# A change to a kernel

A Trainium2 kernel in raw Bass. Each change is traced through the code before it is run; then its result is given, and at the end why.

## The inputs

From the reference program:

~~~python
kernel_name = 'mk_seq_preln_d1_jaxref_r4_a655c6'
~~~

The reference program's inputs, by name, type and shape:

~~~text
L0_attn_x: float32 [4, 512, 512]
L0_attn_Wq: float32 [512, 512]
L0_attn_bq: float32 [512]
L0_attn_Wk: float32 [512, 512]
L0_attn_bk: float32 [512]
L0_attn_Wv: float32 [512, 512]
L0_attn_bv: float32 [512]
L0_attn_Wbeta: float32 [512, 4]
L0_attn_bbeta: float32 [4]
L0_attn_Walpha: float32 [512, 4]
L0_attn_balpha: float32 [4]
L0_ffn_gate_W_packed: int32 [4096, 256]
L0_ffn_gate_scales: float32 [4096, 16]
L0_ffn_up_W_packed: int32 [4096, 256]
L0_ffn_up_scales: float32 [4096, 16]
L0_ffn_down_W_packed: int32 [512, 2048]
L0_ffn_down_scales: float32 [512, 128]
~~~

## The kernel

This version passes the check below. Parts that the changes do not touch are left out, as marked.

~~~python
from contextlib import ExitStack
import concourse.bass as bass
from concourse import mybir
F32 = mybir.dt.float32
F16 = mybir.dt.float16
I32 = mybir.dt.int32
ALU = mybir.AluOpType
ACT = mybir.ActivationFunctionType
NT = 16
NG = 8
NI = NG * 16
XS = 2.0 ** 9
QS = 2.0 ** 10
WS = 2.0 ** 8
IS = 2.0 ** -2
LS = 2.0 ** 8
CODE = WS * 2.0 ** 14
class Waits:
    def __init__(self, eng):
        self.eng, self.seen = eng, {}
    def wait_ge(self, sem, value):
        if self.seen.get(sem.name, 0) < value:
            self.eng.wait_ge(sem, value)
            self.seen[sem.name] = value
class Banks:
    def __init__(self, ring):
        self.ring, self.turn, self.freed = ring, 0, {bank: [] for bank in range(8)}
    def take(self, pe, *free):
        bank = self.ring[self.turn % len(self.ring)]
        self.turn += 1
        for sem, value in self.freed[bank]:
            pe.wait_ge(sem, value)
        self.freed[bank] = free
        return bank
# ... lines 35 to 37 left out
XP = [(0, 0), (1, 0), (0, 1)]
# ... lines 39 to 61 left out
COMBINED = {name: n + 1 for n, name in enumerate(("C11", "C22", "C12"))}
PIECES = {name: n + 1 for n, name in enumerate(("C22", "C21", "even"))}
def piece(m, name):
    return 16 + 3 * (m - 8) + PIECES[name]
def whole(i):
    return i + 1 if i < 16 else piece(i // 2, "C21" if i % 2 else "even")
def pair_base(kind, m, each):
    return each * (2 * (m - 8) + (kind == "up"))
# ... lines 70 to 81 left out
def block_kernel(nc, x, wqkv, bqk, bv, wab, bab, codes, scales, out, cla):
    with ExitStack() as ctx:
        def sb(name, shape, dt):
            return ctx.enter_context(nc.sbuf_tensor(name, shape, dt))
        def sem(name):
            return ctx.enter_context(nc.semaphore(name))
        X1 = sb("X1", [128, NT, 512], F32)
        XT = sb("XT", [128, 2, 4, NT * 128], F16)
# ... lines 90 to 94 left out
        tb = sb("tb", [128, 512], I32)
# ... lines 96 to 98 left out
        babb = sb("babb", [128, 8], F32)
        bqk_s = sb("bqk_s", [128, 8], F32)
        wab_f = sb("wab_f", [128, 4, 8], F32)
        wab_h = sb("wab_h", [128, 2, 4, 8], F16)
# ... lines 103 to 111 left out
        def two(ap):
            return ap.rearrange("p (s n) -> p s n", s=2)
# ... lines 114 to 128 left out
        raw, scl = [load[:, j, :] for j in (0, 2)], [load[:, j, :].bitcast(F32) for j in (1, 3)]
# ... lines 130 to 135 left out
        wf2 = two(bigC[:, :])
        TB = [REG[:, b % 2, b // 2, :].bitcast(F16).rearrange("p (a t k n) -> p a t k n", a=2, t=4, k=2)
              for b in range(4)]
        WR = [WR0, WR1]
        def sums_in(buf, at):
            return [buf[:, q // 2, at + 2 * (q % 2):at + 2 * (q % 2) + 2, :].bitcast(F32) for q in range(4)]
        R = [sums_in(WR1, 8), [two(REG[:, 1, 1, 512 * q:512 * q + 512]) for q in range(4)],
             sums_in(WR0, 4), sums_in(WR0, 8)]
        wq = WR1[:, :, :, :].rearrange("p a m n -> p (a m n)").rearrange("p (a k n) -> p a k n", a=2, k=4)
        qT = REG[:, 0, :, :].rearrange("p b (h t) -> p b h t", h=4)
        kT = REG[:, 1, :, :].rearrange("p b (h t) -> p b h t", h=4)
        flat = vv[:, :, :].rearrange("p a n -> p (a n)")
        stage = WR0[:, :, :, :].rearrange("p a m n -> p (a m n)").bitcast(F32)
        wsrc = [stage[:, 2048 * j:2048 * j + 2048].rearrange("p (k n) -> p k n", k=4) for j in range(3)]
        ihl_r = flat[:, 0:2048].bitcast(F16).rearrange("p (s a t) -> p s a t", s=4, a=2)
        PS = [ctx.enter_context(nc.psum_tensor(f"ps{i}", [128, 512], F32)) for i in range(8)]
        def h4(ap):
            return ap.rearrange("p (h t) -> p h t", h=4)
        def tiles(ap, odd):
            return ap.rearrange("p k (u e n) -> p k u e n", u=2, e=2)[:, :, :, odd, :]
        def flat4(ap):
            return ap.rearrange("p (k u n) -> p k u n", k=2, u=2)
        def small4(i, T):
            return sm[:, i, 4 * T:4 * T + 4]
        def slot(i):
            n, j = i // 4, i % 4
            if n == 2:
                return WR1[:, :, 4 + j, :]
            return ihl_r[:, j] if n >= 3 and n % 2 else ihl_s[:, j]
# ... lines 165 to 178 stand in the diff
        s_k0 = sem("s_k0")
        s_const, s_out = sem("s_const"), sem("s_out")
        s_chunk = [sem(f"s_chunk{k}") for k in range(2)]
        s_setup = sem("s_setup")
        s_stat = {tag: sem(f"s_stat_{tag}") for tag in ("n1", "n2")}
        s_rstd = {tag: sem(f"s_rstd_{tag}") for tag in ("n1", "n2")}
        s_xh = {tag: sem(f"s_xh_{tag}") for tag in ("n1", "n2")}
        s_turn = {tag: sem(f"s_turn_{tag}") for tag in ("n1", "n2")}
        s_hi = {tag: sem(f"s_hi_{tag}") for tag in ("n1", "n2")}
        s_lo = {tag: sem(f"s_lo_{tag}") for tag in ("n1", "n2")}
        s_logit, s_wabh, s_wab, s_wqh, s_wql = (sem(n) for n in ("s_logit", "s_wabh", "s_wab", "s_wqh", "s_wql"))
# ... lines 190 to 196 stand in the diff
        s_kw, s_attn, s_dl, s_yl, s_yg = (sem(n) for n in ("s_kw", "s_attn", "s_dl", "s_yl", "s_yg"))
        s_state, s_yla, s_x1 = (sem(n) for n in ("s_state", "s_yla", "s_x1"))
        s_gu = {kind: sem(f"s_mm_{kind}") for kind in ("gate", "up")}
        s_gelu, s_inter = sem("s_gelu"), sem("s_inter")
        s_ihi, s_ilov, s_ilop, s_dn, s_ev = (sem(n) for n in ("s_ihi", "s_ilov", "s_ilop", "s_dn", "s_ev"))
        s_dq, s_whi, s_wlo, s_wl1 = (sem(n) for n in ("s_dq", "s_whi", "s_wlo", "s_wl1"))
# ... lines 203 to 208 stand in the diff
            if kind == "k":
                return (s_qkv["k"], 4 * b + h - 3) if b else (s_k0, h + 1)
# ... lines 211 to 217 stand in the diff
        def _(eng):
            pe = Waits(eng)
            def turn(tag, T):
# ... lines 221 to 224 left out
                bank = bank_of[tag, T] = banks.take(pe, (s_lo[tag], T + 1))
                for kt in range(4):
                    if tag == "n2":
                        src = xh[:, s, 256 * (kt // 2) + kt % 2:256 * (kt // 2) + 256:2]
                    else:
                        src = xh[:, s, 128 * kt:128 * kt + 128]
                    t = eng.transpose(PS[bank][:, 128 * kt:128 * kt + 128], src, ident[:, :])
                t.then_inc(s_turn[tag], 1)
            def logits(T):
# ... lines 234 to 245 stand in the diff
                pe.wait_ge(s_hi["n1"], needed)
                pe.wait_ge(s_lo["n1"], needed)
                j = "qkv".index(kind)
                bank = bank_of[kind, b, h] = banks.take(pe, evicted(kind, b, h))
                n = 0
                for kt in range(4):
                    pe.wait_ge(s_wqh, WORDER[j] + kt + 1)
                    pe.wait_ge(s_wql, WORDER[j] + kt + 1)
                    for xp, wp in XP:
                        xs = XT[:, xp, kt, 512 * b:512 * b + 512]
                        if kind == "v":
                            lhs, rhs = xs[:, 128 * h:128 * h + 128], wq[:, wp, kt, 1024:1536]
# ... lines 258 to 260 left out
                        mm = eng.matmul(PS[bank][:, :], lhs, rhs, start=(n == 0), stop=(n == 11))
                        n += 1
                mm.then_inc(s_mm[kind], 1)
            def values(hs, then):
# ... lines 265 to 270 left out
                if len(hs) == 2:
                    for h in hs:
                        pe.wait_ge(s_hi["n1"], h + 1)
                        for kt in range(4):
                            pe.wait_ge(s_wqh, kt + 1)
# ... lines 276 to 280 left out
                    for kt in range(4):
                        pe.wait_ge(s_wql, kt + 1)
                        for h in hs:
                            mm = part(h, 0, 1, kt)
                            if kt == 3:
                                mm.then_inc(s_mm["v"], 1)
                else:
                    for h in hs:
# ... lines 289 to 294 left out
                        for kt in range(4):
                            mm = part(h, 1, 0, kt)
                        mm.then_inc(s_mm["v"], 1)
            def gates_sum():
# ... lines 299 to 301 left out
                for i, m in enumerate((upper, ones, lower)):
                    mm = eng.matmul(PS[4][:, 64 * i:64 * i + 64], m[:, :], sm[:, 0, :], start=True, stop=True)
                mm = eng.matmul(PS[4][0:64, 192:320], sm[:, 0, :], upper[:, :], start=True, stop=True)
# ... lines 305 to 312 left out
            def head(T):
# ... lines 314 to 327 left out
                for h in range(4):
                    mm = eng.matmul(PS[4][:, 128 * h:128 * h + 128], kT[:, b % 2, h, 128 * c:128 * c + 128],
                                    qT[:, b % 2, h, 128 * c:128 * c + 128], start=True, stop=True)
                mm.then_inc(s_S, 1)
            def mid(T):
                b, c = T // 4, T % 4
                pe.wait_ge(s_qkv["v"], T + 1)
                if c < 3:
                    dl = bank_of["dl", T] = banks.take(pe, (s_state, 3 * b + c + 1))
                    pe.wait_ge(s_kw, 3 * b + c + 1)
                    for h in range(4):
                        mm = eng.matmul(PS[dl][:, 128 * h:128 * h + 128], kwb[:, 128 * h:128 * h + 128],
# ... lines 340 to 343 left out
                for h in range(4):
                    mm = eng.matmul(PS[yl][:, 128 * h:128 * h + 128], att[:, 128 * h:128 * h + 128],
                                    vv[:, c, 128 * h:128 * h + 128], start=True, stop=True)
                mm.then_inc(s_yl, 1)
                if c >= 1:
                    yg = bank_of["yg", T] = banks.take(pe, (s_x1, 3 * b + c))
                    pe.wait_ge(s_state, 3 * b + c)
                    for h in range(4):
                        mm = eng.matmul(PS[yg][:, 128 * h:128 * h + 128], qT[:, b % 2, h, 128 * c:128 * c + 128],
# ... lines 353 to 360 left out
            def upgate(i):
                g, b, j = i // 16, (i % 16) // 4, i % 4
                buf = WR[g % 2]
# ... lines 364 to 374 left out
                for o, bank, kind in ((0, pg, "gate"), (4, pu, "up")):
# ... lines 376 to 379 left out
                    for kt in range(4):
                        for xp, wp in XP:
                            mm = eng.matmul(bank[:, :], buf[:, wp, o + kt, 128 * j:128 * j + 128],
# ... lines 383 to 385 left out
            def products(kind, m, n, tt):
                g, b, u = m // 8, m % 8 // 2, m % 2
                buf = WR[g % 2]
                e0, o0, t0 = 256 * u, 256 * u + 128, 512 * b
                base, k = (0, 6 * g) if kind == "gate" else (4, 6 * g + 2)
                if m == 8:
                    pe.wait_ge(s_inter, 15 if kind == "gate" else 16)
                    if kind == "up":
                        for sm0, value in (*banks.freed[0], *banks.freed[1]):
                            pe.wait_ge(sm0, value)
                elif kind == "gate":
                    pe.wait_ge(s_gelu, piece(m - 1, "C21"))
                else:
                    pe.wait_ge(s_inter, piece(m - 1, "C21"))
# ... lines 400 to 406 left out
                def toks(k, o):
                    return lambda xp, kt: XT[:, xp, k + kt, t0 + o:t0 + o + 256]
                def sums(t):
                    return lambda xp, kt: TB[b][:, xp, t, kt, :]
                def product(name, w, x):
                    first, n = name in ("P1", "P5", "P2"), 0
                    for kt in range(2):
                        for xp, wp in XP:
                            mm = eng.matmul(half_bank(kind, name), w(wp, kt), x(xp, kt),
                                            start=(first and n == 0), stop=(n == 5),
                                            skip_group_check=True)
                            n += 1
                    mm.then_inc(s_prod, 1)
                product("P1", left(0, e0), toks(0, 0))
# ... lines 421 to 427 stand in the diff
                product("P6", comb(0), sums(1))
                down(n, tt, (0, 1))
                pe.wait_ge(s_snap, pair_base(kind, m, 3) + 2)
                product("P7", comb(1), sums(2))
                down(n, tt, (3, 2))
                pe.wait_ge(s_snap, pair_base(kind, m, 3) + 3)
                product("P4", left(2, o0), sums(3))
                pe.wait_ge(s_comb, pair_base(kind, m, 3) + COMBINED["C22"])
                product("P3", comb(2), toks(2, 256))
            def down(n, tt, js=(0, 1, 2, 3)):
                g = n // 4
                buf = WR[g % 2]
                if js[0] == 0:
                    bank_of["dn", n, tt] = banks.take(pe, (s_ev, 4 * n + tt + 1))
                bank, end = bank_of["dn", n, tt], js[-1] if js[-1] != 1 else None
                for j in js:
                    ih = slot(4 * n + j)
                    weights(6 * g + 4 + j // 2, j % 2)
                    pe.wait_ge(*ilo(4 * n + j))
                    for p, (ip, wp) in enumerate(((0, 0), (0, 1), (1, 0))):
                        mm = eng.matmul(PS[bank][:, :], ih[:, ip, 128 * tt:128 * tt + 128], buf[:, wp, 8 + j, :],
# ... lines 449 to 454 stand in the diff
            pe.wait_ge(s_setup, 4)
            warm(19)
            turn("n1", 0)
            warm(3)
            turn("n1", 1)
            values([0, 1], lambda: turn("n1", 2))
            values([2], lambda: turn("n1", 3))
            values([3], lambda: None)
            for T in range(4, NT):
                if T in QKV_EARLY:
                    qkv(*QKV_EARLY[T])
                turn("n1", T)
# ... lines 467 to 474 left out
            for T in range(NT):
# ... lines 476 to 481 left out
                if T == 10:
                    for tt in range(4):
                        down(0, tt)
                if i >= 0:
# ... lines 486 to 488 left out
                    turn("n2", T - 1)
                    mid(T)
                else:
# ... lines 492 to 498 stand in the diff
                    turn("n2", NT - 1)
                    down(1, 2)
                    down(1, 3)
                if i == 12:
                    for tt in range(4):
                        down(2, tt)
            banks.ring = [6, 7]
            for m in range(8, NI // 2):
                n = m // 2 - 1
                products("gate", m, n, 2 * m % 4)
                products("up", m, n, 2 * m % 4 + 1)
            banks.ring = [6, 2, 3, 7]
# ... lines 511 to 520 stand in the diff
            def turn(tag, T):
                ac.wait_ge(s_turn[tag], T + 1)
                eng.copy(XT[:, 0, :, 128 * T:128 * T + 128], h4(PS[bank_of[tag, T]][:, :])).then_inc(s_hi[tag], 1)
            def weights_high(j, ks):
                for k in ks:
                    ac.wait_ge(s_wv[k] if j == 2 else s_w[j], 16)
                    eng.mul(wq[:, 0, k, 512 * j:512 * j + 512], wsrc[j][:, k, :], QS).then_inc(s_wqh, 1)
            def project(kind, b, h):
                if kind == "q":
                    ac.wait_ge(s_const, 64)
                    ac.wait_ge(s_mm["q"], 4 * b + h + 1)
                    eng.activation(qT[:, b % 2, h, :], PS[bank_of["q", b, h]][:, :], ACT.Identity,
                                   bias=bqk_s[:, h:h + 1], scale=1.0 / (XS * QS)).then_inc(s_qkv["q"], 1)
                elif kind == "k" and b == 0:
                    ac.wait_ge(s_const, 64)
                    ac.wait_ge(s_mm["k"], h + 1)
                    eng.activation(kT[:, 0, h, :], PS[bank_of["k", 0, h]][:, :], ACT.Identity,
                                   bias=bqk_s[:, 4 + h:5 + h], scale=1.0 / (XS * QS)).then_inc(s_k0, 1)
            def gates():
                ac.wait_ge(s_gatev, 3)
                eng.activation(sm[:, 0, :], sm[:, 0, :], ACT.Exp).then_inc(s_gatea, 1)
                eng.activation(sm[:, 1, :], sm[:, 1, :], ACT.Exp).then_inc(s_gatea, 1)
                ac.wait_ge(s_gatev, 8)
# ... lines 544 to 570 left out
            def gelu(i, pg, at=0):
                if i >= 2:
                    ac.wait_ge(*ilo(i - 2))
                eng.activation(fw[:, i % 2, at:at + pg.shape[1]], pg, ACT.Gelu_apprx_tanh, scale=GS).then_inc(s_gelu, 1)
            def inter_high(i):
                n = i // 4
                ac.wait_ge(s_inter, whole(i))
                before = {1: 0, 4: 1}[n] if n in (1, 4) else (n - 2 if n > 4 else -1)
                if before >= 0:
                    ac.wait_ge(s_dn, 4 * before + 4)
                if n == 2:
                    ac.wait_ge(s_mm["v"], NT)
                if n == 3:
                    ac.wait_ge(s_yl, NT)
                eng.copy(slot(i)[:, 0, :], fw[:, i % 2, :]).then_inc(s_ihi, 1)
            def act_tile(i):
                ac.wait_ge(s_gu["gate"], i + 1)
                gelu(i, pair(i)[0][:, :])
                inter_high(i)
            def dq_mul(k):
                g, buf = k // 6, WR[k // 6 % 2]
# ... lines 592 to 602 left out
            def dq_first(k):
                base, buf = k % 6 * 2, WR[k // 6 % 2]
# ... lines 605 to 609 left out
                else:
                    ac.wait_ge(s_dn, 16 * (k // 6 - 1))
                if k == 14:
                    ac.wait_ge(s_tlo, 12)
                eng.copy(tiles(buf[:, 0, base:base + 2, :], 0), tiles(wf[:, :, :], 0)).then_inc(s_whi, 1)
            def dq_second(k):
                base, buf = k % 6 * 2, WR[k // 6 % 2]
                for nib in range(2):
                    ac.wait_ge(s_dq, 6 * k + 5 + nib)
                    eng.copy(buf[:, 0, base + nib, :], wf2[:, nib, :]).then_inc(s_whi, 1)
# ... lines 620 to 624 left out
            def dq_sums(k, first=0, last=4):
                g, base = k // 6, k % 6 // 2 * 4
                kind = "up" if base else "gate"
# ... lines 628 to 630 left out
                parts = [(flat4(tS), high(1)), (a21, tiles(WR[g % 2][:, 0, base:base + 2, :], 1)), (a11, high(0)),
# ... lines 632 to 634 left out
                if k == 13:
                    ac.wait_ge(s_tlo, 12)
                for j in range(first, last):
                    ac.wait_ge(s_chain, 4 * (pair_count(k) - 1) + j + 1)
# ... lines 639 to 645 stand in the diff
                    eng.copy(TB[b][:, 0, t], R[b][q]).then_inc(s_thi, 1)
            def snapshot(kind, m, name):
                v = vals[kind]
                start = {"P1": v[:, 0, 0:256], "P6": v[:, 0, 256:512], "P7": v[:, 1, 256:512]}[name]
                if m == 8:
                    if kind == "gate":
                        ac.wait_ge(s_dq, 60)
# ... lines 653 to 655 left out
                else:
                    ac.wait_ge(s_gelu if kind == "gate" else s_inter, piece(m - 1, "even"))
                ac.wait_ge(s_prod, pair_base(kind, m, 7) + PRODUCT[name])
# ... lines 659 to 668 left out
            eng.mul(wab_h[:, 0, :, :], wab_f[:, :, :], QS).then_inc(s_wabh, 1)
# ... lines 670 to 680 left out
            dk = 0
            for T in range(NT):
# ... lines 683 to 688 left out
                if T >= APART:
                    act_tile(T - APART)
                if T >= 1:
                    turn("n2", T - 1)
# ... lines 693 to 710 stand in the diff
            act_tile(15)
            dk = 10
            for m in range(8, NI // 2):
                oo, ee = 2 * m + 1, 2 * m
                done, k = pair_base("gate", m, 3), 6 * (m // 8 + 1) + (1 if m % 8 == 4 else 3)
                paired = m % 8 in (4, 7)
                snapshot("gate", m, "P1")
                if m > 8:
                    inter_high(oo - 2)
                    inter_high(ee - 2)
                snapshot("gate", m, "P6")
                snapshot("gate", m, "P7")
                ac.wait_ge(s_comb, done + COMBINED["C22"])
# ... lines 724 to 741 stand in the diff
                if not paired and dk < 48:
                    dequant(dk)
                    dk += 1
            inter_high(NI - 1)
            inter_high(NI - 2)
        @block.vector
        def _(eng):
            dv = Waits(eng)
            def stats(tag, T):
# ... lines 751 to 755 left out
                eng.bn_stats(bst[:, s, :], X1[:, T, :]).then_inc(s_stat[tag], 1)
                dv.wait_ge(s_stat[tag], 2 * T + 1)
                eng.bn_aggr(mv[:, s, :], bst[:, s, :]).then_inc(s_stat[tag], 1)
            def apply(tag, T):
# ... lines 760 to 765 left out
                eng.tensor_scalar(xh[:, s, :], X1[:, T, :], mv[:, s, 0:1], rs[:, s, 1:2], ALU.subtract,
                                  ALU.mult).then_inc(s_xh[tag], 1)
            def turn_low(tag, T):
                hi, lo = (XT[:, a, :, 128 * T:128 * T + 128] for a in range(2))
                dv.wait_ge(s_hi[tag], T + 1)
                eng.tensor_tensor(lo, h4(PS[bank_of[tag, T]][:, :]), hi, ALU.subtract).then_inc(s_lo[tag], 1)
            def weights_low(j, ks):
                for k in ks:
# ... lines 774 to 776 left out
                    eng.scalar_tensor_tensor(lo, wsrc[j][:, k, :], QS, hi, ALU.mult, ALU.subtract).then_inc(s_wql, 1)
            def project(kind, b, h):
                f, done = 1.0 / (XS * QS), 4 * b + h + 1
                if kind == "v":
# ... lines 781 to 784 left out
                    eng.scalar_tensor_tensor(vv[:, h, :], PS[bank_of["v", b, h]][:, :], f, bvb[:, :], ALU.mult,
                                             ALU.add).then_inc(s_qkv["v"], 1)
                elif kind == "k" and b >= 1:
                    dv.wait_ge(s_const, 64)
                    dv.wait_ge(s_mm["k"], done)
                    eng.tensor_scalar(kT[:, b % 2, h, :], PS[bank_of["k", b, h]][:, :], f, bqk_s[:, 4 + h:5 + h],
                                      ALU.mult, ALU.add).then_inc(s_qkv["k"], 1)
            def S(i):
                return sm[:, i, :].rearrange("p (t h) -> p t h", h=4)
# ... lines 794 to 802 stand in the diff
                dv.wait_ge(s_gatea, 2)
                eng.tensor_scalar(sm[:, 0, :], sm[:, 0, :], 1.0, None, ALU.add).then_inc(s_gatev, 1)
                eng.tensor_scalar(sm[:, 2, :], sm[:, 1, :], 1.0, None, ALU.add).then_inc(s_gatev, 1)
                dv.wait_ge(s_gatev, 5)
                eng.reciprocal(sm[:, 0, :], sm[:, 0, :]).then_inc(s_gatev, 1)
                eng.tensor_scalar(sm[:, 3, :], sm[:, 2, :], -1.0, None, ALU.add).then_inc(s_gatev, 1)
                dv.wait_ge(s_gatev, 7)
                eng.tensor_scalar(sm[:, 0, :], sm[:, 0, :], 1e-6, None, ALU.add).then_inc(s_gatev, 1)
                eng.tensor_scalar(sm[:, 4, :], sm[:, 3, :], 0.0, None, ALU.is_equal).then_inc(s_gatev, 1)
                eng.tensor_scalar(sm[:, 3, :], sm[:, 3, :], 1e-9, None, ALU.max).then_inc(s_gatev, 1)
                dv.wait_ge(s_gatev, 10)
                eng.reciprocal(sm[:, 3, :], sm[:, 3, :]).then_inc(s_gatev, 1)
                dv.wait_ge(s_gatea, 4)
                dv.wait_ge(s_gatev, 11)
                eng.tensor_tensor(sm[:, 2, :], sm[:, 2, :], sm[:, 3, :], ALU.mult).then_inc(s_gatev, 1)
                dv.wait_ge(s_gatev, 12)
                eng.tensor_tensor(sm[:, 2, :], sm[:, 2, :], sm[:, 4, :], ALU.add).then_inc(s_gatev, 1)
                dv.wait_ge(s_gatev, 13)
                eng.tensor_tensor(sm[:, 2, :], sm[:, 2, :], sm[:, 1, :], ALU.mult).then_inc(s_gatev, 1)
                dv.wait_ge(s_gatev, 14)
                eng.scalar_tensor_tensor(S(5), zb, 0.0, S(2), ALU.max, ALU.add).then_inc(s_gatev, 1)
                dv.wait_ge(s_gatea, 6)
                eng.tensor_copy(cla_t, PS[4][0:64, 192:320]).then_inc(s_cla, 1)
                eng.tensor_copy(sm[:, 1, :], PS[4][:, 0:64]).then_inc(s_cla, 1)
                dv.wait_ge(s_gatev, 15)
                eng.tensor_tensor(sm[:, 8, :], sm[:, 8, :], sm[:, 5, :], ALU.mult).then_inc(s_gatev, 1)
# ... lines 829 to 846 left out
            def mid(T):
                b, c, s = T // 4, T % 4, T % 2
                if c < 3:
# ... lines 850 to 855 left out
                    else:
# ... lines 857 to 859 left out
                        for h in range(4):
                            hs = slice(128 * h, 128 * h + 128)
                            last = eng.scalar_tensor_tensor(
# ... lines 863 to 868 left out
                if c >= 1:
                    yg = PS[bank_of["yg", T]]
                    dv.wait_ge(s_yg, 3 * b + c)
                    for h in range(4):
                        hs = slice(128 * h, 128 * h + 128)
                        last = eng.scalar_tensor_tensor(
                            X1[:, T, hs], yg[:, hs], sm[:, CD, 4 * T + h:4 * T + h + 1], X1[:, T, hs],
                            ALU.mult, ALU.add)
                    last.then_inc(s_x1, 1)
                stats("n2", T)
            def inter(i, pu, done, at=0):
                w = fw[:, i % 2, at:at + pu.shape[1]]
                dv.wait_ge(s_gelu, done)
                eng.scalar_tensor_tensor(w, w, GS * IS, pu, ALU.mult, ALU.mult).then_inc(s_inter, 1)
            def inter_low(i):
                if not on_pool(i):
                    ih = slot(i)
                    dv.wait_ge(s_ihi, nth(i))
                    eng.tensor_tensor(ih[:, 1, :], fw[:, i % 2, :], ih[:, 0, :], ALU.subtract).then_inc(s_ilov, 1)
            def act_tile(i):
                dv.wait_ge(s_gu["up"], i + 1)
                inter(i, pair(i)[1][:, :], i + 1)
                inter_low(i)
            def gather(n, tt):
                T = 4 * (n % 4) + tt
                dv.wait_ge(s_dn, 4 * n + tt + 1)
                eng.scalar_tensor_tensor(X1[:, T, :], PS[bank_of["dn", n, tt]][:, :], 1.0 / (WS * IS), X1[:, T, :],
                                         ALU.mult, ALU.add).then_inc(s_ev, 1)
            def dq_bits(k):
                dq_magnitude(k)
                dq_sign(k)
            def dq_magnitude(k):
                s = place(k)
                dv.wait_ge(s_chunk[s], loaded(k))
# ... lines 903 to 916 stand in the diff
                dv.wait_ge(s_dq, 6 * k + 4)
                if paired and k % 2:
                    dv.wait_ge(s_wlo, wlo_count(k - 1, 0))
                    if k == 7:
                        dv.wait_ge(s_turn["n2"], NT)
                elif paired:
                    if k % 6 == 2:
                        dv.wait_ge(s_wsum, pair_count(k - 1))
                    else:
                        dv.wait_ge(s_wlo, wlo_count(k - 1, 1))
                for nib in range(2):
                    if not paired and k >= 1:
                        if k >= 6 and k % 6 == 4:
# ... lines 930 to 937 stand in the diff
                for n, (out, x, y) in list(enumerate(steps))[first:last]:
                    if n:
                        dv.wait_ge(s_T, 4 * b + n)
                    eng.tensor_tensor(R[b][out], R[b][x], R[b][y], ALU.subtract).then_inc(s_T, 1)
            def combine(kind, m, name):
                v, end = vals[kind], {"C11": "P2", "C22": "P5", "C12": "P3"}[name]
                c = {"C11": v[:, 0, 0:256], "C12": v[:, 0, 256:512], "C22": v[:, 1, 256:512]}[name]
                dv.wait_ge(s_snap, pair_base(kind, m, 3) + {"C11": 1, "C12": 2, "C22": 3}[name])
                dv.wait_ge(s_prod, pair_base(kind, m, 7) + PRODUCT[end])
                eng.tensor_tensor(c, c, half_bank(kind, end), ALU.add).then_inc(s_comb, 1)
# ... lines 948 to 984 left out
            dk = 0
            for T in range(NT):
# ... lines 987 to 996 left out
                if T == 10:
                    for tt in range(4):
                        gather(0, tt)
                if i >= 0:
                    act_tile(i)
                    if T >= 14:
                        gather(1, T - 14)
                    turn_low("n2", T - 1)
                    mid(T)
                else:
                    mid(T)
                    if T >= 1:
# ... lines 1009 to 1014 stand in the diff
            act_tile(10)
            dq_bits(7)
# ... lines 1017 to 1032 stand in the diff
            dk = 10
            for m in range(8, NI // 2):
                oo, ee, n = 2 * m + 1, 2 * m, m // 2 - 1
                if m > 8:
                    inter_low(oo - 2)
                    inter_low(ee - 2)
                    gather((m - 1) // 2 - 1, 2 * (m - 1) % 4 + 1)
# ... lines 1040 to 1079 stand in the diff
            def norm_scale(tag, T):
                s = T % 2
                pl.wait_ge(s_stat[tag], 2 * T + 2)
                eng.tensor_scalar(rs[:, s, 0:1], mv[:, s, 1:2], 1e-5, XS ** -2, ALU.add,
                                  ALU.mult).then_inc(s_rstd[tag], 1)
                pl.wait_ge(s_rstd[tag], 2 * T + 1)
                eng.tensor_tensor(rs[:, s, 1:2], rs[:, s, 0:1], half[:, 0:1], ALU.pow).then_inc(s_rstd[tag], 1)
            def gates():
                pl.wait_ge(s_gatea, 5)
                eng.tensor_scalar(lau_t[:, :], sm[:, 0, :], LS, None, ALU.mult).then_inc(s_gatep, 1)
                pl.wait_ge(s_gatep, 1)
                eng.tensor_tensor(la_h[:, 1, :], lau_t[:, :], la_h[:, 0, :], ALU.subtract).then_inc(s_gatep, 1)
            def decay_rows(T):
                pl.wait_ge(s_gatep, 2)
                pl.wait_ge(s_setup, 5)
                if T < 2:
                    for p in range(2):
                        last = eng.tensor_tensor(
                            h4(lau[:, T, p, :]), upper[:, :].unsqueeze(1).broadcast_to([128, 4, 128]),
                            la_h[:, p, 4 * T:4 * T + 4].unsqueeze(2).broadcast_to([128, 4, 128]), ALU.mult)
                    last.then_inc(s_lau, 1)
                else:
                    row = h4(rows[:, T % 2, :])
                    pl.wait_ge(s_rows[T % 2], 16 * (T // 2))
                    pl.wait_ge(s_cla, 2)
# ... lines 1105 to 1130 left out
            def inter_low(i):
                if on_pool(i):
                    ih = slot(i)
                    pl.wait_ge(s_ihi, nth(i))
                    eng.tensor_tensor(ih[:, 1, :], fw[:, i % 2, :], ih[:, 0, :], ALU.subtract).then_inc(s_ilop, 1)
            def dequant(k):
                base, buf = k % 6 * 2, WR[k // 6 % 2]
# ... lines 1138 to 1168 left out
            def dq_sums(k):
# ... lines 1170 to 1176 left out
                for j, (src, (hi, lo)) in enumerate(parts):
                    pl.wait_ge(s_shi, 4 * (pair_count(k) - 1) + j + 1)
                    last = eng.tensor_tensor(lo, src, hi, ALU.subtract)
                last.then_inc(s_wsum, 1)
            def token_sums(b):
                quad = [(0, 0), (0, 256), (2, 0), (2, 256)]
                pl.wait_ge(s_hi["n2"], 4 * b + 4)
                pl.wait_ge(s_lo["n2"], 4 * b + 4)
                if b == 0:
                    pl.wait_ge(s_mm["v"], NT)
                elif b == 1:
                    pl.wait_ge(s_attn, NT)
                elif b == 2:
                    pl.wait_ge(s_gu["up"], 16)
                else:
                    pl.wait_ge(s_dn, 16)
                for q, (k, o) in enumerate(quad):
                    hi, lo = (XT[:, a, k:k + 2, 512 * b + o:512 * b + o + 256] for a in range(2))
                    eng.tensor_tensor(R[b][q], hi, lo, ALU.add).then_inc(s_R, 1)
            def token_low(b):
                for t, q in enumerate((0, 3, 1, 2)):
                    pl.wait_ge(s_thi, 4 * b + t + 1)
                    eng.tensor_tensor(TB[b][:, 1, t], R[b][q], TB[b][:, 0, t], ALU.subtract).then_inc(s_tlo, 1)
# ... lines 1200 to 1210 left out
            eng.tensor_scalar(lower_h[:, :], lower[:, :], 1.0, None, ALU.mult).then_inc(s_setup, 1)
# ... lines 1212 to 1217 left out
            dk = 0
            for T in range(NT):
# ... lines 1220 to 1223 left out
                    decay_rows(T + 2)
                if T >= APART:
                    inter_low(T - APART)
# ... lines 1227 to 1257 stand in the diff
                    dq_sums(k)
# ... lines 1259 to 1264 stand in the diff
        def _(eng):
            sp = Waits(eng)
            xv = x.rearrange("(b i p) d -> b p i d", b=4, p=128)
            wv = wqkv.rearrange("(k p) n -> k p n", p=128)
            ov = out.rearrange("(t p) d -> t p d", p=128)
            def load_x(b):
                eng.dma_start(X1[:, 4 * b:4 * b + 4, :], xv[b]).then_inc(s_x[b], 16)
            def load_w(j):
                eng.dma_start(wsrc[j], wv[:, :, 512 * j:512 * j + 512].rearrange("k p n -> p k n")).then_inc(s_w[j], 16)
            def load_chunk(k):
                s = place(k)
                if k >= 2:
                    sp.wait_ge(s_dq, 6 * (k - 2 if k <= 10 else k - 1) + 6)
                eng.dma_start(raw[s], codes[k // 6, k % 6]).then_inc(s_chunk[s], 16)
                src = scales[k // 6, k % 6]
                rep = bass.AP(src.tensor, src.offset, [[512, 8], [0, 16], [1, 512]])
                eng.dma_start(scl[s], rep).then_inc(s_chunk[s], 16)
            def load_rows(T):
                if T >= 4:
                    sp.wait_ge(s_dec, T - 1)
                else:
                    sp.wait_ge(s_D, T - 1)
                eng.dma_start(rows[:, T % 2, :], cla[512 * T:512 * T + 512].unsqueeze(0).broadcast_to([128, 512])
                              ).then_inc(s_rows[T % 2], 16)
            for T in range(4):
                eng.dma_start(X1[:, T, :], xv[0, :, T, :]).then_inc(s_x[(0, 4, 5, 6)[T]], 16)
# ... lines 1291 to 1296 left out
            eng.dma_start(bvb[:, :], bv.broadcast_to([128, 512])).then_inc(s_const, 16)
            eng.dma_start(babb[:, :], bab.broadcast_to([128, 8])).then_inc(s_const, 16)
# ... lines 1299 to 1304 left out
            sp.wait_ge(s_cla, 1)
            eng.dma_start(cla.rearrange("(r c) -> r c", c=128), cla_t).then_inc(s_clout, 16)
            sp.wait_ge(s_clout, 16)
# ... lines 1308 to 1310 left out
            for T in range(NT):
                if 4 <= T + 3 < NT:
                    load_rows(T + 3)
                if T in DEQUANTED:
                    load_chunk(k)
# ... lines 1316 to 1325 stand in the diff
    from concourse.bass_utils import run_bass_kernel_spmd as run
    a = {k[3:]: np.asarray(v) for k, v in inputs.items()}
    n = np.arange(4096).reshape(16, 128, 2).transpose(0, 2, 1).reshape(-1)
# ... lines 1329 to 1354 left out
~~~

## The check

Each version is built for the chip and then run in the instruction-level simulator with its race detector on. The run must end, and the outputs must be finite and agree with the reference within bounds. A version can fail by a data race, a semaphore race, a deadlock, NaN or inf, wrong values, a read of memory that it has not written, or a refusal by the build. The simulator fills memory that was never written with NaN and refuses most reads of bytes that still belong to an earlier tile. The race detector takes semaphore waits and drains, with what follows from them, as order. Queue order serves between TensorE's matmuls and transposes, except in the row-tile case below; on another engine it does not order a compute instruction's write after an earlier compute instruction's read, whatever the distance. It also counts as data races, when nothing orders them, two engines on one PSUM bank and 32-partition quadrant, reads included; two matmuls from different row tiles of one tiling mode into one bank and quadrant; and two Pool instructions in which different Q7 cores both read or both write the same 16 partitions, the cores being counted from each operand's start partition. A wait on an engine's compute instruction covers its earlier compute instructions. Most reads of SBUF or PSUM bytes last written under another tensor's name are refused, padding included.

## Change 1, to the kernel above

~~~diff
--- before.py
+++ after.py
@@ -165,14 +165,17 @@
         def pair(i):
             return (PS[4], PS[5]) if i > 10 and i % 2 else (PS[2], PS[3])
         def half_bank(kind, name):
-            chain, side, last = (2, 3, 4) if kind == "gate" else (0, 1, 5)
+            chain, side, last = (2, 3, 4) if kind == "gate" else (0, 1, 4)
             bank = {"P1": chain, "P6": chain, "P7": chain, "P4": chain, "P5": side, "P3": side, "P2": last}[name]
             return PS[bank][:, 0:256]
         def place(k):
             return k % 2 if k < 10 else 0
         def loaded(k):
             return 32 * (k // 2 + 1 if k < 10 else k - 4)
-        u16 = tb[:, :].bitcast(F16)
+        def last_half(cut):
+            return PS[0 if cut.start else bank_of["dn", NI // 4 - 1, 3]][:, 0:256]
+        def codes_in(k):
+            return tb[:, :] if k < 6 else PS[7 if k < 10 else 5][:, :].bitcast(I32)
         s_x = [sem(f"s_in{b}") for b in range(7)]
         s_w = [sem(f"s_w{j}") for j in range(3)]
         s_wv = [sem(f"s_wv{k}") for k in range(4)]
@@ -190,7 +193,7 @@
         s_mm = {kind: sem(f"s_mm_{kind}") for kind in "qkv"}
         s_qkv = {kind: sem(f"s_{kind}") for kind in "qkv"}
         s_gatev, s_gatea, s_gatep, s_cum = (sem(n) for n in ("s_gatev", "s_gatea", "s_gatep", "s_cum"))
-        s_cla, s_clout = sem("s_cla"), sem("s_clout")
+        s_zhi, s_cla, s_clout = sem("s_zhi"), sem("s_cla"), sem("s_clout")
         s_rows = [sem(f"s_rows{s}") for s in range(2)]
         s_lau, s_D, s_dec, s_mask, s_decw = (sem(n) for n in ("s_lau", "s_D", "s_dec", "s_mask", "s_decw"))
         s_kn, s_S, s_ss, s_kscale = (sem(n) for n in ("s_kn", "s_S", "s_ss", "s_kscale"))
@@ -203,6 +206,7 @@
         s_chain, s_shi, s_wsum = (sem(n) for n in ("s_chain", "s_shi", "s_wsum"))
         s_R, s_T, s_thi, s_tlo = (sem(n) for n in ("s_R", "s_T", "s_thi", "s_tlo"))
         s_prod, s_snap, s_comb = sem("s_prod"), sem("s_snap"), sem("s_comb")
+        s_half, s_done = sem("s_half"), sem("s_done")
         def ilo(i):
             return (s_ilop if on_pool(i) else s_ilov), ILO[i]
         def evicted(kind, b, h):
@@ -211,7 +215,7 @@
             return s_qkv[kind], 4 * b + h + 1
         def x1(T):
             return (s_x1, 3 * (T // 4) + T % 4) if T % 4 else (s_yla, T + 1)
-        bank_of = {}
+        bank_of, freed7 = {}, []
         banks = Banks([0, 1, 5, 6, 7])
         block = ctx.enter_context(nc.Block())
         @block.tensor
@@ -234,12 +238,12 @@
                 pe.wait_ge(s_hi["n1"], T + 1)
                 pe.wait_ge(s_lo["n1"], T + 1)
                 pe.wait_ge(s_wab, 1)
-                n = 0
                 for kt in range(4):
-                    for xp, wp in XP:
-                        mm = eng.matmul(PS[4][:, 8 * T:8 * T + 8], XT[:, xp, kt, 128 * T:128 * T + 128],
-                                        wab_h[:, wp, kt, :], start=(n == 0), stop=(n == 11))
-                        n += 1
+                    xs = XT[:, :, kt, 128 * T:128 * T + 128]
+                    eng.matmul(PS[4][:, 16 * T:16 * T + 16], xs[:, 0, :], wab_h[:, :, kt, :], start=(kt == 0),
+                               stop=False)
+                    mm = eng.matmul(PS[4][:, 16 * T:16 * T + 8], xs[:, 1, :], wab_h[:, 0, kt, :], start=False,
+                                    stop=(kt == 3))
                 mm.then_inc(s_logit, 1)
             def qkv(kind, b, h):
                 needed = 4 * b + h + 1 if kind == "v" else 4 * b + 4
@@ -421,7 +425,11 @@
                 if m > 8:
                     pe.wait_ge(s_comb, pair_base(kind, m - 1, 3) + COMBINED["C12"])
                 product("P5", left(0, o0), sums(0))
-                if m == 8:
+                if kind == "up":
+                    pe.wait_ge(s_comb, pair_base("gate", m, 3) + COMBINED["C11"])
+                elif m > 8:
+                    pe.wait_ge(s_comb, pair_base("up", m - 1, 3) + COMBINED["C11"])
+                else:
                     pe.wait_ge(s_inter, 16)
                 product("P2", left(2, e0), toks(2, 0))
                 pe.wait_ge(s_snap, pair_base(kind, m, 3) + 1)
@@ -449,6 +457,22 @@
                                         start=(j == 0 and p == 0), stop=(j == end and p == 2))
                 if end is not None:
                     mm.then_inc(s_dn, 1)
+            def down_last(js):
+                n, tt = NI // 4 - 1, 3
+                if js[0] == 0:
+                    bank_of["dn", n, tt] = banks.take(pe)
+                    pe.wait_ge(s_inter, piece(NI // 2 - 1, "C21"))
+                buf = WR[n // 4 % 2]
+                for j in js:
+                    pe.wait_ge(*ilo(4 * n + j))
+                for cut in (slice(0, 256), slice(256, 512)):
+                    for j in js:
+                        ih = slot(4 * n + j)
+                        for p, (ip, wp) in enumerate(((0, 0), (0, 1), (1, 0))):
+                            mm = eng.matmul(last_half(cut), ih[:, ip, 128 * tt:128 * tt + 128], buf[:, wp, 8 + j, cut],
+                                            start=(j == 0 and p == 0), stop=(j == 2 and p == 2))
+                    if js[0]:
+                        mm.then_inc(s_dn if cut.start else s_half, 1)
             def warm(count):
                 for _ in range(count):
                     eng.transpose(PS[7][:, 0:128], ident[:, :], ident[:, :])
@@ -492,7 +516,10 @@
                     mid(T)
                     if T >= 1:
                         turn("n2", T - 1)
-            banks.ring = [0, 1, 6, 7]
+            freed7.extend(banks.freed[7])
+            banks.ring = [0, 1, 6]
+            banks.turn = 0
+            banks.freed[7] = [(s_dq, 60)]
             for i in range(NT - APART, 16):
                 upgate(i)
                 if i == 11:
@@ -511,10 +538,12 @@
             banks.turn = 0
             pe.wait_ge(s_gelu, piece(NI // 2 - 1, "C21"))
             pe.wait_ge(s_comb, pair_base("gate", NI // 2 - 1, 3) + COMBINED["C12"])
-            for tt in range(4):
+            for tt in range(3):
                 down(NI // 4 - 1, tt, (0, 1))
-            for tt in range(4):
+            down_last((0, 1))
+            for tt in range(3):
                 down(NI // 4 - 1, tt, (3, 2))
+            down_last((3, 2))
         @block.scalar
         def _(eng):
             ac = Waits(eng)
@@ -639,7 +668,7 @@
                     eng.copy(parts[j][1], parts[j][0]).then_inc(s_shi, 1)
             def token_sums(b, first=0, last=4):
                 ac.wait_ge(s_T, 4 * b + 4)
-                ac.wait_ge(s_yg, 12)
+                ac.wait_ge(s_yg, 9 if b == 0 else 12)
                 if b == 3:
                     ac.wait_ge(s_tlo, 8)
                 for t, q in list(enumerate((0, 3, 1, 2)))[first:last]:
@@ -693,18 +722,22 @@
                 if T in DEQUANTED:
                     dequant(dk)
                     dk += 1
+                if T == 14:
+                    token_sums(0)
             act_tile(10)
             dequant(6)
             act_tile(11)
             turn("n2", NT - 1)
             dequant(7)
-            token_sums(0)
             dq_sums(7, 0, 2)
             act_tile(12)
             dq_sums(7, 2, 4)
             dequant(8)
+            token_sums(1)
+            ac.wait_ge(s_gu["gate"], 14)
+            gelu(13, pair(13)[0][:, :])
             dequant(9)
-            act_tile(13)
+            inter_high(13)
             dq_sums(9, 0, 2)
             act_tile(14)
             dq_sums(9, 2, 4)
@@ -724,18 +757,18 @@
                 gelu(oo, vals["gate"][:, 1, 256:512], 256)
                 ac.wait_ge(s_prod, pair_base("gate", m, 7) + PRODUCT["P4"])
                 gelu(oo, half_bank("gate", "P4"))
-                if m in (9, 11, 13):
-                    token_sums((m - 7) // 2, 0, 2)
                 if paired and m < 56:
                     dq_sums(k, 0, 2)
                 snapshot("up", m, "P1")
                 ac.wait_ge(s_comb, done + COMBINED["C12"])
                 gelu(ee, vals["gate"][:, 0, :])
-                if m in (9, 11, 13):
-                    token_sums((m - 7) // 2, 2, 4)
+                if m in (10, 12):
+                    token_sums(m // 2 - 3, 0, 2)
                 if paired and m < 56:
                     dq_sums(k, 2, 3)
                 snapshot("up", m, "P6")
+                if m in (10, 12):
+                    token_sums(m // 2 - 3, 2, 4)
                 if paired and m < 56:
                     dq_sums(k, 3, 4)
                 snapshot("up", m, "P7")
@@ -794,9 +827,13 @@
             def gates():
                 za, zb = z[:, :, 0:4], z[:, :, 4:8]
                 dv.wait_ge(s_logit, NT)
+                both = PS[4][:, 0:256].rearrange("p (t a g) -> p t a g", a=2, g=8)
                 eng.scalar_tensor_tensor(
-                    z[:, :, :], PS[4][:, 0:128].rearrange("p (t g) -> p t g", g=8), 1.0 / (XS * QS),
-                    babb[:, :].unsqueeze(1).broadcast_to([128, NT, 8]), ALU.mult, ALU.add).then_inc(s_gatev, 1)
+                    z[:, :, :], both[:, :, 0, :], 1.0 / (XS * QS),
+                    babb[:, :].unsqueeze(1).broadcast_to([128, NT, 8]), ALU.mult, ALU.add).then_inc(s_zhi, 1)
+                dv.wait_ge(s_zhi, 1)
+                eng.scalar_tensor_tensor(z[:, :, :], both[:, :, 1, :], 1.0 / (XS * QS), z[:, :, :], ALU.mult,
+                                         ALU.add).then_inc(s_gatev, 1)
                 dv.wait_ge(s_gatev, 1)
                 eng.tensor_scalar(S(0), za, -1.0, 80.0, ALU.mult, ALU.min).then_inc(s_gatev, 1)
                 eng.scalar_tensor_tensor(S(1), zb, -1.0, zb, ALU.mult, ALU.min).then_inc(s_gatev, 1)
@@ -903,14 +940,17 @@
                 eng.scalar_tensor_tensor(raw[s], raw[s], 12, raw[s], ALU.logical_shift_left,
                                          ALU.bitwise_or).then_inc(s_dq, 1)
                 dv.wait_ge(s_dq, 6 * k + 1)
-                eng.tensor_scalar(tb[:, :], raw[s], 9, 0x0E000E00, ALU.logical_shift_left,
+                if k == 6:
+                    for sm7, value in freed7:
+                        dv.wait_ge(sm7, value)
+                eng.tensor_scalar(codes_in(k), raw[s], 9, 0x0E000E00, ALU.logical_shift_left,
                                   ALU.bitwise_and).then_inc(s_dq, 1)
             def dq_sign(k):
                 s = place(k)
                 eng.tensor_scalar(raw[s], raw[s], 12, -0x7FFF8000, ALU.logical_shift_left,
                                   ALU.bitwise_and).then_inc(s_dq, 1)
                 dv.wait_ge(s_dq, 6 * k + 3)
-                eng.tensor_tensor(tb[:, :], tb[:, :], raw[s], ALU.bitwise_or).then_inc(s_dq, 1)
+                eng.tensor_tensor(codes_in(k), codes_in(k), raw[s], ALU.bitwise_or).then_inc(s_dq, 1)
             def dq_finish(k):
                 s, paired = place(k), k >= 6 and k % 6 < 4
                 dst = wf2 if paired and k % 2 else wf
@@ -930,8 +970,8 @@
                             dv.wait_ge(s_wsum, pair_count(k - 1))
                         else:
                             dv.wait_ge(s_wlo, wlo_count(k - 1, nib))
-                    eng.scalar_tensor_tensor(dst[:, nib, :], u16[:, nib::2], CODE, scl[s], ALU.mult,
-                                             ALU.mult).then_inc(s_dq, 1)
+                    eng.scalar_tensor_tensor(dst[:, nib, :], codes_in(k).bitcast(F16)[:, nib::2], CODE, scl[s],
+                                             ALU.mult, ALU.mult).then_inc(s_dq, 1)
             def token_sums(b, first=0, last=4):
                 dv.wait_ge(s_R, 4 * b + 4)
                 steps = ((0, 1, 0), (1, 3, 1), (3, 3, 0), (2, 2, 3))
@@ -1009,6 +1049,8 @@
                         turn_low("n2", T - 1)
                 if T + 1 in DEQUANTED:
                     dq_bits(dk)
+                if T == 13:
+                    token_sums(0)
             dq_bits(6)
             apply("n2", NT - 1)
             dq_finish(6)
@@ -1017,16 +1059,17 @@
             act_tile(11)
             turn_low("n2", NT - 1)
             dq_finish(7)
-            token_sums(0)
             gather(1, 2)
             gather(1, 3)
             dq_bits(8)
             act_tile(12)
-            for tt in range(3):
-                gather(2, tt)
+            gather(2, 0)
+            gather(2, 1)
             dq_finish(8)
             dq_bits(9)
+            gather(2, 2)
             gather(2, 3)
+            token_sums(1)
             dq_finish(9)
             for i in range(13, 16):
                 act_tile(i)
@@ -1040,40 +1083,41 @@
                 done = pair_base("up", m, 3)
                 combine("gate", m, "C11")
                 bits = (m == 8 or m % 8 not in (0, 5)) and dk < 48
-                finish = m % 8 not in (4, 7) and dk < 48
-                if m in (9, 11, 13):
-                    token_sums((m - 7) // 2, 2, 4)
-                elif bits:
+                if bits:
                     dq_magnitude(dk)
                 combine("gate", m, "C22")
+                if m in (9, 11):
+                    token_sums(m // 2 - 2, 0, 2)
+                if m in (10, 12):
+                    token_sums(m // 2 - 3, 2, 4)
                 combine("gate", m, "C12")
                 gather(n, 2 * m % 4)
-                if bits and m in (9, 11, 13):
-                    dq_magnitude(dk)
                 if bits:
                     dq_sign(dk)
                 combine("up", m, "C11")
-                if finish and m >= 14:
+                if m % 8 not in (4, 7) and dk < 48:
                     dq_finish(dk)
+                    dk += 1
                 combine("up", m, "C22")
                 dv.wait_ge(s_comb, done + COMBINED["C22"])
                 inter(oo, vals["up"][:, 1, 256:512], piece(m, "C22"), 256)
                 dv.wait_ge(s_prod, pair_base("up", m, 7) + PRODUCT["P4"])
                 inter(oo, half_bank("up", "P4"), piece(m, "C21"))
-                if finish and m < 14:
-                    dq_finish(dk)
-                if finish:
-                    dk += 1
-                if m in (8, 10, 12):
-                    token_sums(m // 2 - 3, 0, 2)
                 combine("up", m, "C12")
                 dv.wait_ge(s_comb, done + COMBINED["C12"])
                 inter(ee, vals["up"][:, 0, :], piece(m, "even"))
             gather(NI // 4 - 2, 3)
             inter_low(NI - 1)
             inter_low(NI - 2)
-            for j in range(4):
+            for j in range(3):
                 gather(NI // 4 - 1, j)
+            for cut in (slice(0, 256), slice(256, 512)):
+                if cut.start:
+                    dv.wait_ge(s_dn, NI)
+                else:
+                    dv.wait_ge(s_half, 1)
+                eng.scalar_tensor_tensor(X1[:, NT - 1, cut], last_half(cut), 1.0 / (WS * IS), X1[:, NT - 1, cut],
+                                         ALU.mult, ALU.add).then_inc(s_ev if cut.start else s_done, 1)
         @block.gpsimd
         def _(eng):
             pl = Waits(eng)
@@ -1227,31 +1271,34 @@
                 if T in DEQUANTED:
                     dequant(dk)
                     dk += 1
+                if T == 13:
+                    token_sums(0)
+                if T == 15:
+                    token_low(0)
             norm_scale("n2", NT - 1)
-            token_sums(0)
             inter_low(10)
             dequant(6)
             dq_difference(7)
             dequant(7)
             dq_chain(7)
             dq_sums(7)
-            token_low(0)
+            token_sums(1)
             dequant(8)
             dq_difference(9)
             dequant(9)
             dq_chain(9)
             dq_sums(9)
-            token_sums(1)
+            token_low(1)
             dk = 10
             for m in range(8, NI // 2):
                 paired, k = m % 8 in (4, 7), 6 * (m // 8 + 1) + (1 if m % 8 == 4 else 3)
                 if m > 8:
                     inter_low(2 * m - 1)
                     inter_low(2 * m - 2)
-                if m in (9, 11, 13):
+                if m in (11, 13):
                     token_low((m - 7) // 2)
-                if m in (8, 10):
-                    token_sums({8: 2, 10: 3}[m])
+                if m == 8:
+                    token_sums(2)
                 if paired and m < 56:
                     dq_difference(k)
                     dq_chain(k)
@@ -1259,6 +1306,8 @@
                 elif not paired and dk < 48:
                     dequant(dk)
                     dk += 1
+                if m == 10:
+                    token_sums(3)
             inter_low(NI - 1)
             inter_low(NI - 2)
         @block.sync
@@ -1316,10 +1365,14 @@
                     k += 1
             for k in range(8, 48):
                 load_chunk(k)
-            for T in range(NT):
+            for T in range(NT - 1):
                 sp.wait_ge(s_ev, 4 * (NI // 4 - 4) + T + 1)
                 eng.dma_start(ov[T], X1[:, T, :]).then_inc(s_out, 16)
-            sp.wait_ge(s_out, 16 * NT)
+            sp.wait_ge(s_done, 1)
+            eng.dma_start(ov[NT - 1, :, 0:256], X1[:, NT - 1, 0:256]).then_inc(s_out, 16)
+            sp.wait_ge(s_ev, NI)
+            eng.dma_start(ov[NT - 1, :, 256:512], X1[:, NT - 1, 256:512]).then_inc(s_out, 16)
+            sp.wait_ge(s_out, 16 * NT + 16)
 def kernel(**inputs):
     import numpy as np
     import concourse.bacc as bacc
~~~

### Trace

1. Hunks in order.
- `half_bank`: the up `P2` moves from PS[5] to PS[4].
- `u16` goes; `last_half` (dn bank and PS[0]) and `codes_in` (tb for k<6, PS[7] for 6..9, PS[5] from 10) arrive.
- New semaphores `s_zhi`, `s_half`, `s_done`; new list `freed7`.
- `logits`: two matmuls per kt, 16 columns per T in PS[4].
- PE waits before `P2`; `down_last`; ring `[0, 1, 6]` with bank 7 held until `(s_dq, 60)`; a new tail.
- ACT: `token_sums(0)` waits `s_yg` 9 and runs at T=14; later sums move; `gelu(13)` is split from `inter_high(13)`.
- DVE: `gates` in two adds, dequantization through `codes_in`, moved sums, gathers and `dq_finish`, split last gather.
- Pool: moved sums and lows. SP: last tile stored in halves.

2. Shared bank 4 for both `P2`. Could the up product overwrite the gate's before it is read? PE waits `pair_base("gate", m, 3) + COMBINED["C11"]` first, and that combine reads the gate `P2`. The gate of m>8 waits for the up C11 of m-1. DVE issues C11, C22, C12 for gate and then up, so the counts match (m=8: 1..3, then 4..6). At m=8 the gate waits `s_inter` 16, which follows gelu(15) and inter(15), the last readers of PS[4] and PS[5]. Up C11 of m-1 sits behind `gather(n, 2*(m-1)%4)`, whose down PE issued inside gate m-1. No cycle.

3. PS[5] from k=10. DVE read PS[5] in `inter(15)`, and queue order does not protect a later DVE write. The first write is `dq_magnitude(10)` at m=8, after `combine("gate", 8, "C11")`, which waits `s_prod` for P2. PE issued that P2 after `s_inter` 16. That is an ordered chain. No later ring contains 5 and no `half_bank` names it, so DVE has the bank alone.

4. PS[7] for k=6..9. `freed7` is filled while the PE block is traced, before the vector block, as `bank_of` already is. `dq_magnitude(6)` waits on it before writing. Can that wait be for something DVE does later? The entries come from bank 7's last take inside the T loop (`s_ev` of dn(1,1)). The printed DVE work for them is in its own T loop, ahead of `dq_bits(6)`. With ring `[0, 1, 6]` PE leaves 7 alone. Ring `[6, 7]` then finds `(s_dq, 60)` = 6*9+6, the second `dq_finish(9)`. `dq_finish(9)` depends on nothing in the m loop, so PE is released.

5. Reuse of the codes buffer from one k to the next: `dq_finish(6)` makes `s_dq` 42; `dq_magnitude(7)` waits 43 before writing PS[7], which orders the write after the reads. The other k work alike. DVE writes are int32, a legal 4-byte PSUM write; the fp16 strided read is element-aligned, as the Trainium skill's PSUM page allows for reads. Each instruction has one PSUM tensor input: the OR takes codes and SBUF raw, the finish takes codes and SBUF scl.

6. Logits. For T=0, kt=0: columns 0:16 with start, moving operand `wab_h[:, :, 0, :]` (2×8=16), then columns 0:8 with start False. By the PSUM page the bits of those columns are set, so it adds. Columns 0:8 hold xh·wh + xl·wh, columns 8:16 hold xh·wl, the same three products as XP. The next T's start clears bits only, not finished data. T=15 ends at column 256, and `both` spans 0:256. The stop flag falls on the narrower matmul; every group is issued whole before the next start in that bank. Whether the builder tracks groups by exact slice, or objects to a 2×8 operand against 16 columns, no printed line says. `s_zhi` orders the second add after the first, and `s_gatev` still gets one increment, so later counts hold. `gates_sum` overwrites PS[4] after values derived from z.

7. `token_sums(0)` earlier. TB[0] = REG[:, 0, 0], the qT of even b; its last reader is the yg of T=11, the ninth `s_yg` (3*2+3). Wait 9 is exact, and PE's heads of b=2 come earlier on PE. R[0] lies in WR1 rows 8..11 under wq, and Pool waits `s_mm["v"]` 16. Could that wait stall DVE at T=13 for ever? The lines where PE issues v(3,3) are left out. `inter_high(8)` on ACT at T=14 already needs the same count, but that does not settle T=13. No printed line shows v(3,3) depending on DVE work after T=13. ACT at T=14 waits `s_T` 4, which DVE supplies at T=13. `token_low(0)` on Pool at T=15 follows `s_thi`.

8. `token_sums(1)`: Pool after `dq_sums(7)`, behind `s_attn` 16; DVE after `gather(2, 3)`; ACT after `dequant(8)`. Does `gather(2, 3)` come free? Takes after the reset are 0 (turn 15), 1, 6 (dn1), 0, 1, 6, 0 (dn2). down(2,3) waits the s_ev of gather(2,0), which DVE issues earlier; down(2,2) waits gather(1,3), also earlier. `dq_finish(8)` waits `s_wsum`, fed by ACT's `dq_sums(7, 2, 4)` after `act_tile(12)`, and DVE's `act_tile(12)` is before it. `gelu(13)` then precedes DVE's `act_tile(13)`, so `inter_high(13)` is satisfied.

9. Sums 2 and 3. Pool 2 at m=8 (`s_gu["up"]` 16), DVE halves at m=9 and 10, ACT at m=10, low at m=11, needed by products at m=12. Pool 3 at the end of m=10, behind `dequant(12)` and `s_dn` 16 (downs of m=8, 9); DVE at m=11 and 12, ACT at m=12, low at m=13, needed at m=14. DVE blocked at m=11 needs only `dequant(12)` and earlier work, whose finish it did at m=10. TB[3] covers R[1], and ACT waits `s_tlo` 8. ACT's k=13 and k=14 waits for `s_tlo` 12 are met by Pool at m=11.

10. Earlier `dq_finish` for m=8..13: at m=9, k=11 needs `dequant(10)` from the end of m=8; at m=13, k=14 needs Pool's `dq_sums(13)` of m=12. Both lie behind. Bits and finish alternate correctly over m=12/13 and 15/16.

11. Tail. Ring `[6, 2, 3, 7]`: tt 0..2 take 6, 2, 3, and `down_last` takes 7. Its second half goes to PS[0], after `s_inter` for m=63's C21, the last reader of the up `P4`. The missing `weights` calls were made by the tt=0..2 downs on the same rows. With js (3, 2) the stop falls on j=2, p=2. Cut 0 raises `s_half`, cut 1 brings `s_dn` to 128. DVE reads bank 7 while PE writes bank 0. `s_ev` ends at 127+1=128=NI; SP's first 15 stores need at most 127; `s_out` is 15*16+32=272=16*NT+16. The two X1 halves are disjoint.

12. No fault was found. The riskiest new access is DVE's write of PS[7] and PS[5]; `dv.wait_ge(sm7, value)`, `(s_dq, 60)` and the gate `P2` wait on `s_inter` 16 close it. What stays open is the builder's view of the narrower accumulating logits matmul and the unprinted place of v(3,3). The forecast is a pass.

Verdict before the run: it passes the check (chance of passing: 78 in 100).

### Result

The version passed the check. It also gave the right result on a Trainium2 chip.

## Why change 1 passed

A near version failed with a data race:

~~~text
PsumBankConflict: PSUM bank conflict (core 0): DVE READ(ps01) and the earlier PE WRITE(ps01) both use PSUM bank 0, partitions 0-31, and nothing orders them: the earlier instruction is PE instruction #1756 and engine DVE is only synchronized with PE instructions through #1732.
Prior Instruction I-2138 :  PE Matmult out=[dt.float32@ps01_set:[[1024, 128], [1, 256]]] in=[dt.float16@REG_set+768:[[16384, 128], [1, 256]], dt.float16@bigA_set+4864:[[6144, 128], [1, 128]]] start_tensor_calc=False stop_tensor_calc=True tile_size=(128, 128) tile_position=(0, 0)  update:S[s_prod]++1
[cut]
~~~

From that version to this one:

~~~diff
--- before.py
+++ after.py
@@ -149,7 +149,5 @@
         wsrc = [stage[:, 2048 * j:2048 * j + 2048].rearrange("p (k n) -> p k n", k=4) for j in range(3)]
         ihl_r = flat[:, 0:2048].bitcast(F16).rearrange("p (s a t) -> p s a t", s=4, a=2)
-        pair01 = ctx.enter_context(nc.psum_tensor("ps01", [128, 2, 512], F32))
-        PS = [pair01[:, i, :] for i in range(2)]
-        PS += [ctx.enter_context(nc.psum_tensor(f"ps{i}", [128, 512], F32)) for i in range(2, 8)]
+        PS = [ctx.enter_context(nc.psum_tensor(f"ps{i}", [128, 512], F32)) for i in range(8)]
         def h4(ap):
             return ap.rearrange("p (h t) -> p h t", h=4)
@@ -168,5 +166,5 @@
             return (PS[4], PS[5]) if i > 10 and i % 2 else (PS[2], PS[3])
         def half_bank(kind, name):
-            chain, side, last = (2, 3, 4) if kind == "gate" else (0, 1, 5)
+            chain, side, last = (2, 3, 4) if kind == "gate" else (0, 1, 4)
             bank = {"P1": chain, "P6": chain, "P7": chain, "P4": chain, "P5": side, "P3": side, "P2": last}[name]
             return PS[bank][:, 0:256]
@@ -178,10 +176,5 @@
             return PS[0 if cut.start else bank_of["dn", NI // 4 - 1, 3]][:, 0:256]
         def codes_in(k):
-            return tb[:, :] if k < 6 else PS[7][:, :].bitcast(I32) if k < 10 else pair01[:, :, 256:512].bitcast(I32)
-        def code_values(k, nib):
-            values = codes_in(k).bitcast(F16)
-            return values[:, nib::2] if k < 10 else values[:, :, nib::2]
-        def as_codes(k, ap):
-            return ap if k < 10 else two(ap)
+            return tb[:, :] if k < 6 else PS[7 if k < 10 else 5][:, :].bitcast(I32)
         s_x = [sem(f"s_in{b}") for b in range(7)]
         s_w = [sem(f"s_w{j}") for j in range(3)]
@@ -433,5 +426,9 @@
                     pe.wait_ge(s_comb, pair_base(kind, m - 1, 3) + COMBINED["C12"])
                 product("P5", left(0, o0), sums(0))
-                if m == 8:
+                if kind == "up":
+                    pe.wait_ge(s_comb, pair_base("gate", m, 3) + COMBINED["C11"])
+                elif m > 8:
+                    pe.wait_ge(s_comb, pair_base("up", m - 1, 3) + COMBINED["C11"])
+                else:
                     pe.wait_ge(s_inter, 16)
                 product("P2", left(2, e0), toks(2, 0))
@@ -947,5 +944,5 @@
                     for sm7, value in freed7:
                         dv.wait_ge(sm7, value)
-                eng.tensor_scalar(codes_in(k), as_codes(k, raw[s]), 9, 0x0E000E00, ALU.logical_shift_left,
+                eng.tensor_scalar(codes_in(k), raw[s], 9, 0x0E000E00, ALU.logical_shift_left,
                                   ALU.bitwise_and).then_inc(s_dq, 1)
             def dq_sign(k):
@@ -954,5 +951,5 @@
                                   ALU.bitwise_and).then_inc(s_dq, 1)
                 dv.wait_ge(s_dq, 6 * k + 3)
-                eng.tensor_tensor(codes_in(k), codes_in(k), as_codes(k, raw[s]), ALU.bitwise_or).then_inc(s_dq, 1)
+                eng.tensor_tensor(codes_in(k), codes_in(k), raw[s], ALU.bitwise_or).then_inc(s_dq, 1)
             def dq_finish(k):
                 s, paired = place(k), k >= 6 and k % 6 < 4
@@ -974,6 +971,6 @@
                         else:
                             dv.wait_ge(s_wlo, wlo_count(k - 1, nib))
-                    eng.scalar_tensor_tensor(as_codes(k, dst[:, nib, :]), code_values(k, nib), CODE,
-                                             as_codes(k, scl[s]), ALU.mult, ALU.mult).then_inc(s_dq, 1)
+                    eng.scalar_tensor_tensor(dst[:, nib, :], codes_in(k).bitcast(F16)[:, nib::2], CODE, scl[s],
+                                             ALU.mult, ALU.mult).then_inc(s_dq, 1)
             def token_sums(b, first=0, last=4):
                 dv.wait_ge(s_R, 4 * b + 4)
~~~

The place most easily broken is where DVE keeps the dequantization codes from k=10 on. In the near version `codes_in` put them in `pair01[:, :, 256:512]`, the upper columns of PSUM banks 0 and 1, while `half_bank` gave the up products `P5`, `P3` and the chain banks 0 and 1, columns 0:256. The columns are disjoint, but the check counts two engines on one bank and 32-partition quadrant as a race. The message shows it: a DVE read of `ps01` in bank 0 against a PE matmul into `ps01`, 256 columns wide, updating `s_prod`, with DVE synchronized only through PE #1732 and the write at #1756. Likely the read is DVE's use of the codes; the message does not print that instruction.

Here the line `PS[7 if k < 10 else 5]` gives the codes bank 5 alone. That is possible because the up `P2` moved to bank 4, `(0, 1, 4)`, and the two `P2` products sharing bank 4 are ordered by `pe.wait_ge(s_comb, pair_base("gate", m, 3) + COMBINED["C11"])` and its counterpart for the up product of m-1. The first write of bank 5 follows `s_inter` 16 through the gate `P2`. The Trainium skill's PSUM page states the same bank and quadrant rule, so disjoint columns do not help.

The trace in hindsight. The forecast was right. Steps 2 and 3 decided it: the shared bank 4 is ordered by the combine waits, and bank 5 belongs to DVE alone from k=10. Recounted: gate C11 of m=8 gives `s_comb` 1; `(s_dq, 60)` is 6*9+6; `s_out` ends at 15*16+32=272.

Step 7 rested on the left-out place of v(3,3), and step 4 on left-out T-loop lines. The pass settles both, and the builder's view of the narrower logits matmul, in the simulator; the chip result was also right.

To carry over. When an engine's scratch data moves into PSUM, check that no other engine touches that bank and quadrant unordered, whatever the columns; when a bank is freed by sharing another, check that each new writer waits for the previous product's reader.
